# A change to a kernel

A Trainium2 kernel in raw Bass for eight cores. Each change is traced through the code before it is run; then its result is given, and at the end why.

## The inputs

The reference program's inputs, by name, type and shape, before any split over the cores:

~~~text
x: float32 [16, 256, 128]
ctx_512: float32 [16, 1601, 64]
g_xattn: float32 [1]
g_ffn: float32 [1]
L0_xattn_Wk: float32 [128, 128]
L0_xattn_bk: float32 [128]
L0_xattn_Wq: float32 [128, 128]
L0_xattn_bq: float32 [128]
L0_xattn_Wv: float32 [128, 128]
L0_xattn_bv: float32 [128]
L0_xattn_Wck: float32 [64, 128]
L0_xattn_bck: float32 [128]
L0_xattn_Wcq: float32 [128, 128]
L0_xattn_bcq: float32 [128]
L0_xattn_Wcv: float32 [64, 128]
L0_xattn_bcv: float32 [128]
L0_xattn_Wp: float32 [128, 128]
L0_xattn_bp: float32 [128]
L0_ffn_rw1: float32 [128, 512]
L0_ffn_rb1: float32 [512]
L0_ffn_rw2: float32 [512, 8]
L0_ffn_rb2: float32 [8]
L0_ffn_w1: float32 [8, 128, 512]
L0_ffn_b1: float32 [8, 512]
L0_ffn_w2: float32 [8, 512, 128]
L0_ffn_b2: float32 [8, 128]
~~~

## The kernel

This version passes the check below. Parts that the changes do not touch are left out, as marked.

~~~python
from contextlib import ExitStack
import concourse.bass as bass
from concourse import mybir
from concourse.alu_op_type import AluOpType as ALU
F32 = mybir.dt.float32
F32R = mybir.dt.float32r
BF16 = mybir.dt.bfloat16
U32 = mybir.dt.uint32
ACT = mybir.ActivationFunctionType
AX_X = mybir.AxisListType.X
CORES = 8
P = 128
T = 256
C = 128
H = 16
D = C // H
GROUP = 4
GROUPS = H // GROUP
# ... lines 19 to 26 left out
EARLY = 9
WARM_UP = 24
WARM_FROM, WARM_LAST = 28, 4
CROSS, SELF = 0, 1
def join_stats(nc, dve, stats, joined, mean, var_eps, joined_1, joined_2, eps_done, count):
    nc.vector.tensor_tensor(joined[:, :, 0:2], stats[:, :, 1:3], stats[:, :, 4:6], ALU.add)
    nc.vector.tensor_tensor(joined[:, :, 2], stats[:, :, 1], stats[:, :, 4], ALU.subtract).then_inc(joined_1, 1)
    dve.wait_ge(joined_1, count)
    nc.vector.tensor_scalar(mean, joined[:, :, 0], 0.5, None, ALU.mult)
    nc.vector.tensor_scalar(joined[:, :, 3], joined[:, :, 1], 1.0 / C, EPS, ALU.mult, ALU.add)
# ... lines 37 to 40 left out
def layer(nc, x, ctx_t, w, k_rows, gate_rows, out):
    B = x.shape[0]
# ... lines 43 to 46 left out
    KW = T + NCH * P
    STEPS = (NCH - 1) // PAIR + 2
    assert (NCH - 1) % PAIR == 0
    NG = B * GROUPS
    ALL = NG * STEPS
    PHASES, PER_GROUP = ALL // 2, STEPS // 2
# ... lines 53 to 59 left out
    BANKS = 3
    SUB = B * T // P
    E, HID = w["ffn_w"].shape[0], w["rw1"].shape[1]
    M, NE = HID // P, E + 1
    HALVED = 2
    SCORES = [(step, k) for step in range(ALL) for k in range(GROUP if step % STEPS < STEPS - 1 else 1)]
# ... lines 66 to 80 stand in the diff
            before -= 1
        return before
    def hidden_no(e, m, b):
        return b * HALVED * M + e * M + m if e < HALVED else B * HALVED * M + (e - HALVED) * M + m
    def parts_no(e, m, b):
        return b * M + m if e == 1 else B * M + (e - HALVED) * M + m
    UNITS = [("cross", qt, i, kc) for i in range(GROUP) for qt in range(2) for kc in range(QUARTERS)]
    OWN_UNITS = [("self", qt, i, 0) for qt in range(2) for i in (0, 2)]
    CROSS_UNITS, UNITS = UNITS, UNITS + OWN_UNITS
    NU = len(UNITS)
# ... lines 91 to 93 left out
    def unit_at(n, u):
        return (UNITS if n == 0 else MIXED_UNITS)[u]
    HEAD_UNITS = 2 * QUARTERS
    UNITS_AHEAD = [11, 8, 9, 8]
    assert len(UNITS_AHEAD) == PER_GROUP and sum(UNITS_AHEAD) == NU
# ... lines 99 to 104 stand in the diff
            first, last = (EARLY + (NU - EARLY) * t // (PER_GROUP - LEAD) for t in (p, p + 1))
        else:
            first, last = sum(UNITS_AHEAD[:pos]), sum(UNITS_AHEAD[:pos + 1])
        return n + 1, list(range(first, last)) if n + 1 < NG else []
    def slot(units, j):
        return units[len(units) * j // SLOTS:len(units) * (j + 1) // SLOTS]
    def turns_in_ring(n):
        return n < NG - 2
    def shift_in_ring(n):
        return n < NG - 1
    RING = [("unit", 0, u) for u in range(NU)] + [("shift", 0, 0)] + [("unit", 1, u) for u in range(EARLY)]
    for phase in range(PHASES):
        group, at = divmod(phase, PER_GROUP)
        n, units = ahead(phase)
        for j in range(SLOTS):
# ... lines 120 to 128 stand in the diff
        def psum(name, shape):
            return ctx.enter_context(nc.psum_tensor(name, shape, F32))
        def sem(name):
            return ctx.enter_context(nc.semaphore(name))
        wc = sb("wc", [P, 2 * C])
        wa = sb("wa", [P, w["wa"].shape[1]])
        wb = sb("wb", [P, w["wb"].shape[1]])
        wq, wk, wcq, bias = wa[:, 0:C], wa[:, C:2 * C], wa[:, 2 * C:3 * C], wa[:, 3 * C:3 * C + 3]
        wv, wp, bv_row, bp_row, gate_in = wb[:, 0:C], wb[:, C:2 * C], wb[:, 2 * C:3 * C], wb[:, 3 * C:4 * C], wb[:, 4 * C:4 * C + 1]
        gate, bp_gated = sb("gate", [P, 1]), sb("bp_gated", [P, C])
        ident_b = sb("ident_b", [P, P], BF16)
        mask_q = sb("mask_q", [P, P], BF16)
        ident, minus_half = sb("ident", [P, P]), sb("minus_half", [P, SUB])
        x_new = sb("x_new", [P, SUB, C])
        up_hi, up_lo = sb("up_hi", [P, NE, HID], F32R), sb("up_lo", [P, NE, HID], F32R)
        down_hi, down_lo = sb("down_hi", [P, E, M, C], F32R), sb("down_lo", [P, E, M, C], F32R)
# ... lines 145 to 150 left out
        x_in, xn, xn_t = sb("x_in", [P, SUB, C]), sb("xn", [P, SUB, C]), sb("xn_t", [P, B * T])
# ... lines 152 to 158 left out
        kx = sb("kx", [P, GROUPS, KW], F32R)
        KEY_PARTS, QUERY_PARTS = (0, 0, 1), (0, 1, 0)
        q = [sb(f"q{n}", [P, GROUP, 2, T], F32R) for n in range(QSLOTS)]
        v = [sb(f"v{b}", [P, NCH + 2, H, VW]) for b in range(B)]
        max_x, max_s = sb("max_x", [P, GROUP, 2, QUARTERS]), sb("max_s", [P, GROUP, 2])
        neg_max = sb("neg_max", [P, GROUP, 2, 2])
        shift = sb("shift", [P, GROUP * 36], F32R)
        shift_t = sb("shift_t", [P, P], F32R)
        q_rows, head_mask = sb("q_rows", [P, 2, T], F32R), sb("head_mask", [P, GROUP])
        probs = sb("probs", [P, 2, GROUP, PAIR * T])
        y_raw = xn[:, :, :].rearrange("p (s t) c -> p s (t c)", s=2)
        y_rec, y_scaled_sb = sb("y_rec", [P, 4 * GROUP]), sb("y_scaled_sb", [P, 4 * GROUP, D])
        y_tok, y_t = sb("y_tok", [P, B, 2, C]), sb("y_t", [P, T])
        w_raw = ctx_in[:, 0:w["ffn_w"].shape[2]]
        ps_s = psum("ps_s", [P, BANKS, 512])
        ps_a = psum("ps_a", [P, BANKS, 512])
        ps_y = psum("ps_y", [P, 2, T])
        ps_m = psum("ps_m", [P, 512])
# ... lines 177 to 182 left out
        probs_of = [probs[:, 0, :, :], probs[:, 1, :, :], k_flat[:, 0:GROUP * PAIR * T].rearrange("p (i n) -> p i n", i=GROUP)]
# ... lines 184 to 187 left out
        TR, HW = B * T, M * B * T
# ... lines 189 to 194 left out
        assert (NG - 1) % QSLOTS == 1
        hid_router, acc, rows_n, y = carve(k_flat, HW, TR, TR, TR)
        hid = [by_m(hid_router), by_m(probs_flat[:, 0:HW])]
        hid_hi = [by_m(q_flat[n][:, 0:HW]) for n in (0, 2)]
        x_hi, x_lo = carve(q_parts_flat, TR, TR)
        hid_lo_0, hid_lo_1 = carve(kx_flat[:, 0:(GROUPS - 1) * KW], HW, HW)
# ... lines 201 to 203 left out
        spread = [t.rearrange("p (e n) -> p e n", n=TR) for t in
                  carve(q_flat[(NG - 1) % QSLOTS].bitcast(F32), 2 * TR, 2 * TR) + carve(probs_flat[:, HW:2 * HW], 2 * TR, 2 * TR)]
        rows_n, y = (t.rearrange("p (t c) -> p t c", c=C) for t in (rows_n, y))
# ... lines 207 to 210 left out
        prob = prob.rearrange("p (k t) -> p k t", k=2)
        pick = pick.rearrange("p (k t e) -> p k t e", k=2, t=SUB)
        RING_H, RING_O = BANKS, BANKS + 1
        ps_h, ps_o = ps_a, ps_s
# ... lines 215 to 221 stand in the diff
        half_set, head_mask_set, ones_set, pads_set, v_ones_set = (
            sem("half_set"), sem("head_mask_set"), sem("ones_set"), sem("pads_set"), sem("v_ones_set"))
        y_zeroed, rows_zeroed = sem("y_zeroed"), sem("rows_zeroed")
        gate_set, bp_gated_set, x_plus_set = sem("gate_set"), sem("bp_gated_set"), sem("x_plus_set")
# ... lines 226 to 231 left out
        kx_in = [sem(f"kx{g}_in") for g in range(GROUPS)]
# ... lines 233 to 237 left out
        unit_ready, unit_reduced = sem("unit_ready"), sem("unit_reduced")
        neg_done, shift_hi, shift_lo = sem("neg_done"), sem("shift_hi"), sem("shift_lo")
        shift_ps, shift_t_done, shift_in = sem("shift_ps"), sem("shift_t_done"), sem("shift_in")
        scores_ready, exp_done, pv_done = sem("scores_ready"), sem("exp_done"), sem("pv_done")
        probs_masked = sem("probs_masked")
        y_copied, y_turned, y_rec_done, y_scaled, y_added = (
            sem("y_copied"), sem("y_turned"), sem("y_rec_done"), sem("y_scaled"), sem("y_added"))
        yt_ps, yt_done, out_ps = sem("yt_ps"), sem("yt_done"), sem("out_ps")
        w_loaded = sem("w_loaded")
        w_hi, w_split = sem("w_hi"), sem("w_split")
        x1_done = sem("x1_done")
# ... lines 249 to 251 left out
        rows_rstd_done, rows_n_done, turned = sem("rows_rstd_done"), sem("rows_n_done"), sem("turned")
        small_set = sem("small_set")
        ffn_gate_set = sem("ffn_gate_set")
        x_hi_done, x_lo_done = sem("x_hi_done"), sem("x_lo_done")
# ... lines 256 to 269 left out
        LATER_COLS = [slice(0, T)] + [slice(T + n * 512, T + min((n + 1) * 512, TC)) for n in range(NCK)]
# ... lines 271 to 278 left out
        def _(sp):
            def load_later_keys(g):
                rows = slice(g * GROUP * D, (g + 1) * GROUP * D)
                for a, part in enumerate(KEY_PARTS):
                    sp.dma_start(kx[a:P:4, g, 0:KEYS].bitcast(F32), k_rows[rows, part, :]).then_inc(kx_in[g], DMA)
            def load_keys(g, cols, done):
                rows = slice(g * GROUP * D, (g + 1) * GROUP * D)
                for a, part in enumerate(KEY_PARTS):
                    if done is kx_in[0] and a == 2 and cols.start == T:
# ... lines 288 to 290 left out
                    sp.dma_start(kx[a:P:4, g, cols].bitcast(F32), k_parts[rows, part, cols]).then_inc(done, DMA)
            def load_query_rows(n, kinds, done):
                b, g = divmod(n, GROUPS)
                rows = slice(g * GROUP * D, (g + 1) * GROUP * D)
                for a, part in enumerate(QUERY_PARTS):
                    sp.dma_start(q_rows[a:P:4, kinds, :].bitcast(F32), q_parts[rows, b, part, kinds, :].bitcast(F32)).then_inc(done, DMA)
            def load_queries(n):
                sp.wait_ge(spread_done, n)
                if n == 1:
                    sp.wait_ge(first_spread, GROUP)
                if n == GROUPS:
                    sp.wait_ge(later_lo, 1)
                load_query_rows(n, slice(0, 2), rows_in)
            def store_shift(n):
                sp.wait_ge(shift_t_done, n + 1)
                dst = q[n % QSLOTS][SHIFT:P:SHIFT_STEP, :, :, :].bitcast(F32).rearrange("p i s n -> p (i s n)")
                sp.dma_start(dst, shift_t[:, :].bitcast(F32)).then_inc(shift_in, DMA)
            def load_weights(e):
# ... lines 309 to 313 left out
                src = w["rw1"] if e == 0 else w["ffn_w"][e - 1]
                sp.dma_start(w_raw[:, 0:src.shape[1]], src).then_inc(w_loaded, DMA)
# ... lines 316 to 336 left out
            for n, cols in enumerate(LATER_COLS):
                sp.wait_ge(later_lo, n + 1)
                sp.dma_start(k_rows[:, :, cols], later_k[:, :, cols]).then_inc(later_k_stored, DMA)
            store_shift(0)
            for g in range(2, GROUPS):
# ... lines 342 to 344 left out
            for n in range(1, NG):
# ... lines 346 to 348 left out
                if 2 <= n <= GROUPS + 1:
                    sp.wait_ge(scores_ready, SCORES_UNTIL[STEPS * (n - 1)])
                    load_later_keys(n - 2)
                if n + 2 < NG:
                    load_queries(n + 2)
                load_weights(n)
            for e in range(NG, NE):
# ... lines 356 to 359 left out
            for j in range(E // 2):
                src = gate_rows[2 * j:2 * j + 2, :].rearrange("(a e) n -> a e n", a=1).broadcast_to([P, 2, TR])
                sp.dma_start(spread[j], src).then_inc(spread_in[j], DMA)
# ... lines 363 to 368 left out
        def _(pe):
            read_by = {}
            def after_read(bank, reader, count):
                if bank in read_by:
# ... lines 373 to 379 stand in the diff
                n, d = divmod(s, STEPS)
# ... lines 381 to 390 stand in the diff
                    if n < GROUPS:
                        pe.wait_ge(pads_set, 1)
                    pe.wait_ge(shift_in, (n + 1) * DMA)
                c, j = divmod(k, 2)
                out, q_n, heads = score_banks[score_bank(number)], q[n % QSLOTS], slice(2 * j, 2 * j + 2)
                k0 = T + (PAIR * d + c) * P
                if d < STEPS - 2 or (d == STEPS - 2 and c == 0):
                    chunk, rows = (kx[:, g, k0:k0 + P] if d < STEPS - 2 else kx[:, g, KW - P:KW]), q_n[:, heads, CROSS, :]
                elif d == STEPS - 2:
                    chunk, rows = kx[:, g, 0:P], q_n[:, heads, SELF, :]
# ... lines 401 to 419 stand in the diff
                    if u == 0:
                        pe.wait_ge(kx_in[0], 3 * DMA)
                    if u % HEAD_UNITS == 0 and u < GROUP * HEAD_UNITS:
                        pe.wait_ge(first_spread, u // HEAD_UNITS + 1)
                    if u == NU - GROUP:
# ... lines 425 to 427 left out
                elif u == 0:
                    pe.wait_ge(kx_in[g], (b + 1) * 3 * DMA)
                    pe.wait_ge(spread_done, n + 1)
                out, q_n = ring_bank("unit", n, u), q[n % QSLOTS]
                kind, qt, i, kc = unit_at(n, u)
                if kind == "cross":
                    width, k0 = (QW, T + kc * QW) if kc < QUARTERS - 1 else (LAST_W, KEYS - LAST_W)
                    mm = pe.matmul(out[:, 0:width], q_n[:, i, CROSS, qt * P:(qt + 1) * P], kx[:, g, k0:k0 + width],
                                   start=True, stop=True)
                else:
                    own = slice(qt * P, (qt + 1) * P)
                    both = out.rearrange("p (h n) -> p h n", n=T)
                    pe.matmul(both[:, :, own], ident_b[:, :], mask_q[:, :].unsqueeze(1).broadcast_to([P, 2, P]),
                              start=True, stop=False, skip_group_check=True)
                    for h in range(2):
                        mm = pe.matmul(both[:, h, 0:(qt + 1) * P], q_n[:, i + h, SELF, own], kx[:, g, 0:(qt + 1) * P],
                                       start=False, stop=(h == 1), skip_group_check=True)
                mm.then_inc(unit_ready, 1)
            def pv(s):
                n, d = divmod(s, STEPS)
                b, g = divmod(n, GROUPS)
                if d == 0:
                    if n > 0:
                        pe.wait_ge(y_copied, n)
                    else:
                        pe.wait_ge(y_zeroed, 1)
# ... lines 454 to 457 left out
                if d < STEPS - 2:
                    pe.wait_ge(exp_done, SCORES_UNTIL[s + 1])
                else:
                    pe.wait_ge(probs_masked, 2 * n + d - (STEPS - 2) + 1)
                for c in range(PAIR if d < STEPS - 1 else 1):
                    t = PAIR * d + c
                    for i in range(GROUP):
                        p_i, v_i, y_i = probs_at(s)[:, i, :], v[b][:, t, GROUP * g + i, :], ps_y[32 * i:32 * i + VW, :, :]
                        if t < NCH:
                            keys = P if t < NCH - 1 else TAIL
                            mm = pe.matmul(y_i[:, CROSS, :], v_i[0:keys, :], p_i[0:keys, c * T:(c + 1) * T],
                                           start=(t == 0), stop=(t == NCH - 1))
                        elif t == NCH:
                            mm = pe.matmul(y_i[:, SELF, :], v_i, p_i[:, T:2 * T], start=True, stop=False)
                        else:
                            mm = pe.matmul(y_i[:, SELF, P:T], v_i, p_i[:, 0:P], start=False, stop=True)
                mm.then_inc(pv_done, 1)
            def shift_job(n):
                pe.wait_ge(shift_lo, n + 1)
# ... lines 477 to 483 stand in the diff
            def turn_y(n):
                pe.wait_ge(y_copied, n + 1)
                if turns_in_ring(n):
                    bank = ring_bank("turn", n)
                else:
                    after_read("m", y_scaled, n + 1)
                    bank = ps_m
                for st in range(2):
                    for t in range(2):
                        at = (2 * st + t) * P
                        mm = pe.transpose(bank[:, at:at + P], y_raw[:, st, t * P:(t + 1) * P], ident[:, :])
# ... lines 495 to 508 stand in the diff
                k0, k1 = n * 512, min((n + 1) * 512, TC)
                pe.matmul(bank[:, 0:k1 - k0], wc[:, 0:C], ctx_in[:, k0:k1], start=True, stop=True).then_inc(ck_ps, 1)
            def cv_chunk(b, ch, name, bank):
                n, at = divmod(ch, 4)
                if at == 0:
                    after_read(name, cv_done, b * NCV + n + 1)
                keys = P if ch < NCH - 1 else TAIL
                mm = pe.matmul(bank[0:keys, at * C:(at + 1) * C], ctx_in[:, ch * P:ch * P + keys],
                               wc[:, C:2 * C], start=True, stop=True)
                if at == 3 or ch == NCH - 1:
                    mm.then_inc(cv_ps, 1)
            def qk_job(b, name, bank):
                after_read(name, *((qk_lo, 1) if b == 0 else (later_hi, 1)))
                tokens = xn_t[:, b * T:(b + 1) * T]
                pe.matmul(bank[:, 0:T], wq, tokens, start=True, stop=True)
# ... lines 524 to 537 stand in the diff
                    pe.wait_ge(silu_done, n - RING_H + 1)
                if e < HALVED and m == 0:
                    pe.wait_ge(x_hi_done, b + 1)
                if b == 0 and m == 0:
                    pe.wait_ge(w_split, e + 1)
                cols = slice(m * P, (m + 1) * P)
                rows = slice(b * T, (b + 1) * T) if e < HALVED else slice(0, TR)
                bank = ps_h[:, (n + 1) % RING_H, 0:rows.stop - rows.start]
                pe.matmul(bank, up_hi[:, e, cols], x_hi[:, rows], start=True, stop=False)
                pe.matmul(bank, up_lo[:, e, cols], x_hi[:, rows], start=False, stop=False)
                if e < HALVED and m == 0:
                    pe.wait_ge(x_lo_done, b + 1)
                pe.matmul(bank, up_hi[:, e, cols], x_lo[:, rows], start=False, stop=True).then_inc(up_ready, 1)
            def router_down(b, t):
                if b == 0 and t == 0:
                    pe.wait_ge(fb_in, DMA)
                    pe.wait_ge(y_copied, NG)
# ... lines 555 to 557 left out
                for m in range(M):
                    mm = pe.matmul(ps_t[:, t * E:(t + 1) * E], hid[0][:, m, t * P:(t + 1) * P],
                                   rw2_sb[:, m, :], start=(m == 0), stop=(m == M - 1))
                if t % 2 == 1:
                    mm.then_inc(logits_ps, 1)
            def down(e, m, b=0):
                pe.wait_ge(hid_hi_done, parts_no(e, m, b) + 1)
                if m == 0:
                    if e > RING_O:
                        pe.wait_ge(weighed_done, e - RING_O)
                    elif e == 1:
                        pe.wait_ge(exp_done, len(SCORES))
                rows = slice(b * T, (b + 1) * T) if e < HALVED else slice(0, TR)
                bank, hs = out_banks[(e - 1) % RING_O][:, rows], e % 2
                pe.matmul(bank, down_hi[:, e - 1, m, :], hid_hi[hs][:, m, rows], start=(m == 0), stop=False)
                pe.matmul(bank, down_lo[:, e - 1, m, :], hid_hi[hs][:, m, rows], start=False, stop=False)
                pe.wait_ge(hid_lo_done, parts_no(e, m, b) + 1)
                mm = pe.matmul(bank, down_hi[:, e - 1, m, :], hid_lo[hs][:, m, rows], start=False, stop=(m == M - 1))
                if m == M - 1 and (e >= HALVED or b == B - 1):
                    mm.then_inc(down_ready, 1)
            def transpose_gates():
                pe.wait_ge(gates_done, 1)
                for t in range(SUB):
                    mm = pe.transpose(ps_t[0:E, t * P:(t + 1) * P], gates[:, t, :], ident[:, :])
                mm.then_inc(gates_ps, 1)
            def turn_sum():
                pe.wait_ge(added, E - 2)
                for t in range(SUB):
                    rows = slice(t * P, (t + 1) * P)
                    mm = pe.transpose(ps_t[:, rows], acc[:, rows], ident[:, :])
                mm.then_inc(sum_ps, 1)
            def turn_last():
                pe.wait_ge(weighed_done, E - 1)
                for b in range(B):
                    pe.wait_ge(last_weighed, b + 1)
                    for t in range(2 * b, 2 * b + 2):
                        rows = slice(t * P, (t + 1) * P)
                        mm = pe.transpose(last_banks[b][:, (t - 2 * b) * P:(t - 2 * b + 1) * P], weighed[:, E % 2, rows], ident[:, :])
                    mm.then_inc(ffn_out_ps, 1)
            s_bank = [(("s", n), ps_s[:, n, :]) for n in range(BANKS)]
            a_bank = [(("a", n), ps_a[:, n, :]) for n in range(BANKS)]
            pe.wait_ge(idents_zero, 3)
            for _ in range(WARM_UP):
                pe.matmul(ps_m[:, :], mask_q[:, :], mask_q[:, :].unsqueeze(1).broadcast_to([P, 4, P]), start=True, stop=True)
            pe.wait_ge(idents_set, 2)
            pe.wait_ge(xn_done, 1)
            after_read("m", xnt_done, 1)
            for t in range(SUB):
                mm = pe.transpose(ps_m[:, t * P:(t + 1) * P], xn[:, t, :], ident[:, :])
            mm.then_inc(xnt_ps, 1)
            pe.wait_ge(xnt_done, 1)
            pe.wait_ge(wa_in, DMA)
            after_read(a_bank[1][0], cq_lo, 1)
# ... lines 611 to 616 left out
            for ch in range(NCH):
                cv_chunk(0, ch, *s_bank[ch // 4 % BANKS])
            pe.wait_ge(wb_in, DMA)
            after_read("m", v_done, 1)
# ... lines 621 to 626 stand in the diff
                    keep_warm()
                if u == LATER_AT[0]:
                    qk_job(1, *s_bank[NCV % BANKS])
                elif u in LATER_AT:
# ... lines 631 to 633 left out
                    ck_job(1, n - 1, *s_bank[(NCV + n) % BANKS])
                if u in CV_AT:
                    ch = CV_AT.index(u)
                    cv_chunk(1, ch, *s_bank[(CV_BANK + ch // 4) % BANKS])
            shift_job(0)
            for u in range(EARLY - GROUP):
                unit(1, u)
                keep_warm()
                for ch in range(len(CV_AT), NCH) if u == 2 else ():
                    cv_chunk(1, ch, *s_bank[(CV_BANK + ch // 4) % BANKS])
            for _ in range(WARM_LAST):
                keep_warm()
            for k in range(GROUP):
                scores(0, k)
                unit(1, EARLY - GROUP + k)
            for p in range(PHASES):
                n, units = ahead(p)
                done, at = divmod(p, PER_GROUP)
                for j in range(SLOTS):
                    for u in slot(units, j):
                        unit(n, u)
                    if at == 0 and j == TURN_AT and done > 0:
# ... lines 656 to 666 stand in the diff
                    scores(2 * p + 1 + j // GROUP, j % GROUP)
                if p in ROUTER_PHASES:
                    up(0, ROUTER_PHASES.index(p))
                if p > 0:
                    pv(2 * p)
                pv(2 * p + 1)
            up(0, RING_H - 1)
            turn_y(NG - 1)
            up(0, RING_H)
# ... lines 676 to 693 left out
            for e in range(HALVED, NE):
                for m in range(M):
                    if e < E:
                        up(e, m)
                    elif m < M - 1:
# ... lines 699 to 708 left out
        def _(act):
            def exp(s, k):
                if (s, k) not in SCORE_NO:
                    return
                number, d = SCORE_NO[s, k], s % STEPS
                if k == 0 and s in (2, 3):
                    act.wait_ge(pv_done, s - 1)
                elif k == 0 and s == 4:
                    act.wait_ge(first_own_in, 3 * DMA)
                    for g in range(GROUPS):
                        act.wait_ge(kx_in[g], 3 * DMA)
                elif k == 0 and s > 4:
                    act.wait_ge(pv_done, s - 2)
                act.wait_ge(scores_ready, number + 1)
                c, j = divmod(k, 2)
# ... lines 724 to 727 left out
                act.activation(out, score_banks[score_bank(number)].rearrange("p (i n) -> p i n", n=width), ACT.Exp,
                               scale=SCALE).then_inc(exp_done, 1)
            def copy_y(n):
                act.wait_ge(pv_done, STEPS * (n + 1))
                if n >= 1:
                    act.wait_ge(y_turned, n)
                act.activation(y_raw[:, :, :], ps_y[:, :, :], ACT.Copy).then_inc(y_copied, 1)
            def copy_heads(b):
# ... lines 736 to 748 stand in the diff
                act.activation(k_parts[:, 0, T + k0:T + k1].bitcast(F32R), bank[:, 0:k1 - k0], ACT.Copy).then_inc(ck_hi, 1)
            def cv(b, n, bank):
                act.wait_ge(cv_ps, b * NCV + n + 1)
                full = min(4 * n + 4, NCH - 1) - 4 * n
                a = None
                if full > 0:
                    a = act.activation(v[b][:, 4 * n:4 * n + full, :, 0:D],
                                       bank[:, 0:full * C].rearrange("p (a h d) -> p a h d", h=H, d=D), ACT.Copy)
                if 4 * n + 4 >= NCH:
                    a = act.activation(v[b][0:TAIL, NCH - 1, :, 0:D],
                                       bank[0:TAIL, full * C:(full + 1) * C].rearrange("p (h d) -> p h d", d=D), ACT.Copy)
# ... lines 760 to 767 left out
            def later_ck(n, bank):
                act.wait_ge(ck_ps, NCK + n)
                cols = LATER_COLS[n]
                act.activation(later_k[:, 1, cols], bank[:, 0:cols.stop - cols.start], ACT.Copy)
                act.activation(later_k[:, 0, cols].bitcast(F32R), bank[:, 0:cols.stop - cols.start], ACT.Copy).then_inc(later_hi, 1)
            def qk(bank):
                act.wait_ge(qk_ps, 1)
                act.activation(q_parts[:, 0, 0, SELF, :], bank[:, 0:T], ACT.Identity, bias=bias[:, 0:1])
# ... lines 776 to 782 stand in the diff
                n, rows = hidden_no(e, m, b), rows_of(e, b)
                act.wait_ge(up_ready, n + 1)
                if m == 0 and e == 2:
                    act.wait_ge(logits_ps, B)
                elif m == 0 and e > 2:
                    act.wait_ge(down_ready, e - 2)
                act.activation(hid[e % 2][:, m, rows], ps_h[:, (n + 1) % RING_H, 0:rows.stop - rows.start],
                               ACT.Silu, bias=up_b[:, e, m:m + 1]).then_inc(silu_done, 1)
            def hidden_hi(e, m, b=0):
                rows = rows_of(e, b)
                act.wait_ge(silu_done, hidden_no(e, m, b) + 1)
                act.activation(hid_hi[e % 2][:, m, rows], hid[e % 2][:, m, rows], ACT.Copy).then_inc(hid_hi_done, 1)
            def copy_gates_t():
                act.wait_ge(gates_ps, 1)
                act.activation(gates_t, ps_t[0:E, :], ACT.Copy).then_inc(gates_t_done, 1)
            s_bank, a_bank = [ps_s[:, n, :] for n in range(BANKS)], [ps_a[:, n, :] for n in range(BANKS)]
            act.wait_ge(xnt_ps, 1)
            act.activation(xn_t[:, :], ps_m[:, :], ACT.Copy).then_inc(xnt_done, 1)
# ... lines 801 to 811 left out
            for n in range(NCV):
                cv(0, n, s_bank[n % BANKS])
            later_qk(s_bank[NCV % BANKS])
            for n in range(1, len(LATER_COLS)):
                later_ck(n, s_bank[(NCV + n) % BANKS])
            for n in range(NCV - 1):
                cv(1, n, s_bank[(CV_BANK + n) % BANKS])
            shift_rows(0)
            cv(1, NCV - 1, s_bank[(CV_BANK + NCV - 1) % BANKS])
            act.wait_ge(later_k_stored, len(LATER_COLS) * DMA)
            for k in range(GROUP):
                exp(0, k)
            for p in range(PHASES):
                done, at = divmod(p, PER_GROUP)
                if at == 0 and done > 0:
                    copy_y(done - 1)
                for j in range(SLOTS):
                    exp(2 * p + 1 + j // GROUP, j % GROUP)
                    if at == 2 and j == SHIFT_AT and done + 1 < NG:
                        shift_rows(done + 1)
                    if done == GROUPS and at == 1 and j == GROUP - 1:
                        copy_heads(0)
                    if done == GROUPS + 1 and at == 1 and j == GROUP - 1:
                        rows_hi(0)
            act.wait_ge(pv_done, ALL - 2)
            silu(0, 0)
            copy_y(NG - 1)
            silu(0, 1)
            silu(0, 2)
            copy_heads(B - 1)
# ... lines 842 to 861 left out
            hidden_hi(E, M - 1)
        @block.vector
        def _(dve):
            def reduce_unit(n, u):
# ... lines 866 to 872 stand in the diff
                    out, src = max_s[:, i:i + 2, qt], src.rearrange("p (h n) -> p h n", n=T)[:, :, 0:(qt + 1) * P]
                nc.vector.tensor_reduce(out, src, AX_X, ALU.max).then_inc(unit_reduced, 1)
            def shift_parts(n):
                dve.wait_ge(unit_reduced, NU * (n + 1))
# ... lines 877 to 882 left out
                own = shift[:, :].rearrange("p (i x) -> p i x", i=GROUP)
                hi, lo = own[:, :, 0:4], own[:, :, 16:20]
                if n == 0:
                    dve.wait_ge(shift_zeroed, 1)
                nc.vector.tensor_copy(hi, flat).then_inc(shift_hi, 1)
                dve.wait_ge(shift_hi, n + 1)
                nc.vector.tensor_tensor(lo, flat, hi.bitcast(F32), ALU.subtract).then_inc(shift_lo, 1)
# ... lines 890 to 897 stand in the diff
                                        y_rec[:, :].unsqueeze(2).broadcast_to([P, 4 * GROUP, D]), ALU.mult).then_inc(y_scaled, 1)
                dve.wait_ge(y_scaled, n + 1)
                halves = y_scaled_sb[:, :, :].rearrange("p (s t i) d -> p s t (i d)", s=2, t=2)
                nc.vector.tensor_tensor(y_tok[:, b, :, g * GROUP * D:(g + 1) * GROUP * D], halves[:, CROSS, :, :],
                                        halves[:, SELF, :, :], ALU.add).then_inc(y_added, 1)
# ... lines 903 to 909 stand in the diff
                tiles = slice(2 * b, 2 * b + 2)
                dve.wait_ge(x1_done, b + 1)
                for t in range(2 * b, 2 * b + 2):
                    a = nc.vector.bn_stats(stats[:, t, :], x_new[:, t, :])
# ... lines 914 to 917 left out
            def scale_rows(b):
                dve.wait_ge(rows_rstd_done, b + 1)
                for g in range(GROUPS):
                    dve.wait_ge(kx_in[g], 3 * DMA)
                for t in range(2 * b, 2 * b + 2):
                    a = nc.vector.tensor_scalar(rows_n[:, t, :], x_new[:, t, :], mean[:, t:t + 1], rstd[:, t:t + 1],
                                                ALU.subtract, ALU.mult)
                a.then_inc(rows_n_done, 1)
# ... lines 926 to 932 stand in the diff
                dve.wait_ge(hid_hi_done, parts_no(e, m, b) + 1)
                hs = e % 2
                nc.vector.tensor_tensor(hid_lo[hs][:, m, rows], hid[hs][:, m, rows], hid_hi[hs][:, m, rows].bitcast(F32),
                                        ALU.subtract).then_inc(hid_lo_done, 1)
# ... lines 937 to 944 left out
            def weigh_last(b):
                rows = slice(b * T, (b + 1) * T)
# ... lines 947 to 949 left out
                nc.vector.scalar_tensor_tensor(weighed[:, E % 2, rows], out_banks[(E - 1) % RING_O][:, rows], b2_cols[:, E - 1:E],
                                               spread[(E - 1) // 2][:, (E - 1) % 2, rows], ALU.add, ALU.mult).then_inc(last_weighed, 1)
            def best_two():
                dve.wait_ge(logits_ps, B)
                nc.vector.tensor_tensor(logits[:, :, :], ps_t[:, 0:SUB * E].rearrange("p (t e) -> p t e", e=E),
                                        rb2_row.rearrange("p (a e) -> p a e", a=1).broadcast_to([P, SUB, E]),
# ... lines 956 to 962 left out
                nc.vector.tensor_tensor(diff, best[:, :, 0], best[:, :, 1], ALU.subtract).then_inc(diff_done, 1)
# ... lines 964 to 982 left out
            def add_sum():
                dve.wait_ge(sum_ps, 1)
                nc.vector.scalar_tensor_tensor(y, ps_t.rearrange("p (t c) -> p t c", c=C),
                                               ffn_gate[:, 0:1], x_new[:, :, :], ALU.mult, ALU.add).then_inc(sum_added, 1)
            def finish(b):
# ... lines 988 to 990 left out
                nc.vector.scalar_tensor_tensor(y[:, tiles, :], last_banks[b][:, 0:T].rearrange("p (t c) -> p t c", c=C),
                                               ffn_gate[:, 0:1], y[:, tiles, :], ALU.mult, ALU.add).then_inc(y_done, 1)
            def lo_part(out_lo, hi, src, bias_col):
                return nc.vector.scalar_tensor_tensor(out_lo, src, bias_col, hi, ALU.add, ALU.subtract)
            def ck(n, bank):
                dve.wait_ge(ck_hi, n + 1)
                k0, k1 = n * 512, min((n + 1) * 512, TC)
                nc.vector.tensor_tensor(k_parts[:, 1, T + k0:T + k1].bitcast(F32R), bank[:, 0:k1 - k0],
                                        k_parts[:, 0, T + k0:T + k1], ALU.subtract).then_inc(ck_lo, 1)
# ... lines 1000 to 1003 left out
            s_bank, a_bank = [ps_s[:, n, :] for n in range(BANKS)], [ps_a[:, n, :] for n in range(BANKS)]
            nc.vector.memset(wc[LAST_ROWS, :], 0.0).then_inc(rows_zeroed, 1)
            nc.vector.memset(ctx_in[LAST_ROWS, :], 0.0).then_inc(rows_zeroed, 1)
            nc.vector.memset(ps_y[:, :, :], 0.0).then_inc(y_zeroed, 1)
            nc.vector.memset(q_rows[:, :, :].bitcast(F32), 0.0).then_inc(q_rows_zeroed, 1)
            nc.vector.memset(shift[:, :].bitcast(F32), 0.0).then_inc(shift_zeroed, 1)
# ... lines 1010 to 1016 left out
            for t in range(SUB):
                a = nc.vector.tensor_scalar(xn[:, t, :], x_in[:, t, :], mean[:, t:t + 1], rstd[:, t:t + 1],
                                            ALU.subtract, ALU.mult)
# ... lines 1020 to 1029 left out
            for b in range(B):
                a = nc.vector.tensor_tensor(v[b][:, NCH:NCH + 2, :, 0:D],
                                            ps_m[:, b * 2 * C:(b + 1) * 2 * C].rearrange("p (t h d) -> p t h d", h=H, d=D),
                                            bv_row.rearrange("p (a h d) -> p a h d", a=1, d=D).broadcast_to([P, 2, H, D]), ALU.add)
# ... lines 1034 to 1036 left out
            for i in range(GROUP):
                nc.vector.tensor_scalar(q[0][:, i, CROSS, :], q_rows[:, CROSS, :].bitcast(F32), head_mask[:, i:i + 1], None,
                                        ALU.mult).then_inc(first_spread, 1)
            for u in range(NU):
# ... lines 1041 to 1045 left out
            for p in range(PHASES):
                done, at = divmod(p, PER_GROUP)
                n, units = ahead(p)
                for j in range(SLOTS):
                    for u in slot(units, j):
                        reduce_unit(n, u)
                    if at == 0 and j == TURN_AT and done > 0:
                        scale_y(done - 1)
                if NU - 1 in units:
                    shift_parts(n)
                if done == GROUPS and at == 1:
                    residual(0)
                if done == GROUPS and at == 2:
                    norm_rows(0)
                if done == GROUPS + 1 and at == 0:
                    scale_rows(0)
                if done == GROUPS + 1 and at == 1:
                    rows_lo(0)
            scale_y(NG - 1)
            residual(B - 1)
            norm_rows(1)
            for m in range(2):
                hidden_lo(1, m)
            scale_rows(1)
            for m in range(2, M):
                hidden_lo(1, m)
            rows_lo(1)
# ... lines 1073 to 1098 left out
        def _(pool):
            nc.gpsimd.memset(minus_half[:, :], -0.5).then_inc(half_set, 1)
            for m in (ident, ident_b):
# ... lines 1102 to 1104 left out
            for m in (ident, ident_b):
# ... lines 1106 to 1109 left out
            nc.gpsimd.affine_select(out=head_mask[:, :], in_=head_mask[:, :], compare_op=ALU.is_ge, fill=0.0, base=0,
                                    pattern=[[-HEAD_ROWS, GROUP]], channel_multiplier=1).then_inc(head_mask_set, 1)
            pool.wait_ge(head_mask_set, 2)
            nc.gpsimd.affine_select(out=head_mask[:, :], in_=head_mask[:, :], compare_op=ALU.is_ge, fill=0.0, base=HEAD_ROWS - 1,
                                    pattern=[[HEAD_ROWS, GROUP]], channel_multiplier=-1).then_inc(head_mask_set, 1)
# ... lines 1115 to 1122 left out
            for g in range(1, GROUPS):
                nc.gpsimd.memset(kx[:, g, 0:KEYS].bitcast(F32), 1.0).then_inc(ones_set, 1)
            pool.wait_ge(ones_set, GROUPS)
# ... lines 1126 to 1133 left out
            nc.gpsimd.tensor_tensor(x_in[:, :, :], x_in[:, :, :], bp_gated[:, :].unsqueeze(1).broadcast_to([P, SUB, C]),
                                    ALU.add).then_inc(x_plus_set, 1)
            def spread_queries(n):
# ... lines 1137 to 1143 left out
                for i in range(GROUP):
# ... lines 1145 to 1147 left out
            def mask_probs(n):
                for own in range(2):
                    s = STEPS * n + STEPS - 2 + own
                    pool.wait_ge(exp_done, SCORES_UNTIL[s + 1])
                    at = T * (1 - own)
                    tile = probs_at(s)[:, :, at:at + P]
                    nc.gpsimd.affine_select(out=tile, in_=tile, compare_op=ALU.is_ge, fill=0.0, base=0,
                                            pattern=[[0, GROUP], [1, P]], channel_multiplier=-1).then_inc(probs_masked, 1)
# ... lines 1156 to 1177 left out
            for n, cols in enumerate(LATER_COLS):
# ... lines 1179 to 1181 left out
                nc.gpsimd.tensor_tensor(later_k[:, 1, cols].bitcast(F32R), later_k[:, 1, cols], later_k[:, 0, cols],
                                        ALU.subtract).then_inc(later_lo, 1)
# ... lines 1184 to 1200 left out
def build(nc, a, out):
    B = a["x"].shape[0]
    gate_rows = nc.dram_tensor("gate_rows", [a["ffn_w"].shape[0], B * T], F32, kind="Internal").ap()
# ... lines 1204 to 1206 left out
def kernel(**inputs):
# ... lines 1208 to 1213 left out
    def rows(v):
# ... lines 1215 to 1242 left out
~~~

## The check

Each version is built for the chip and then run in the instruction-level simulator with its race detector on. The run must end, and the outputs must be finite and agree with the reference within bounds. A version can fail by a data race, a semaphore race, a deadlock, NaN or inf, wrong values, a read of memory that it has not written, or a refusal by the build. The simulator fills memory that was never written with NaN and refuses most reads of bytes that still belong to an earlier tile.

## Change 1, to the kernel above

~~~diff
--- before.py
+++ after.py
@@ -66,15 +66,11 @@
     SCORE_NO = {score: number for number, score in enumerate(SCORES)}
     SCORES_UNTIL = [SCORE_NO.get((step, 0), len(SCORES)) for step in range(ALL + 1)]
     WIDE_FROM = SCORES_UNTIL[ALL - 11]
-    SMALL_BANK = BANKS + 1
+    UNIT_BANKS = BANKS + 1
     def score_bank(number):
         if number >= WIDE_FROM:
             return (number - WIDE_FROM) % (BANKS + 1)
-        s, k = SCORES[number]
-        if k < BANKS:
-            return k
-        small = divmod((s - 1) // 2, PER_GROUP) in ((GROUPS, 1), (GROUPS + 1, 1))
-        return 0 if small else SMALL_BANK
+        return number % BANKS
     def bank_before(number):
         before = number - 1
         while score_bank(before) != score_bank(number):
@@ -99,6 +95,7 @@
     QSLOTS = 3
     SLOTS = 2 * GROUP
     TURN_AT, SHIFT_AT = 4, 2
+    HEADS_AT, PROJECT_AT, ROWS_AT = 1, 6, 2
     def ahead(p):
         n, pos = divmod(p + LEAD, PER_GROUP)
         if n == 0:
@@ -120,9 +117,14 @@
             RING += [("unit", n, u) for u in slot(units, j)]
             if at == 0 and j == TURN_AT and group > 0 and turns_in_ring(group - 1):
                 RING.append(("turn", group - 1, 0))
+            if group == GROUPS and at == 1 and j == HEADS_AT:
+                RING.append(("heads", 0, 0))
+            if group == GROUPS + 1 and at == 1 and j == ROWS_AT:
+                RING.append(("rows", 0, 0))
             if at == 2 and j == SHIFT_AT and group + 1 < NG and shift_in_ring(group + 1):
                 RING.append(("shift", group + 1, 0))
     RING_PLACE = {entry: k for k, entry in enumerate(RING)}
+    RING_LAST = [max(k for k in range(len(RING)) if k % UNIT_BANKS == bank) for bank in range(UNIT_BANKS)]
     with ExitStack() as ctx:
         def sb(name, shape, dt=F32):
             return ctx.enter_context(nc.sbuf_tensor(name, shape, dt))
@@ -215,7 +217,10 @@
         ps_t = ps_y[:, :, :].rearrange("p s t -> p (s t)")
         out_banks = [ps_o[:, n, :] for n in range(BANKS)] + [ps_m[:, :]]
         last_banks = [ps_o[:, 0, :], ps_o[:, 1, :]]
-        score_banks = [ps_s[:, n, :] for n in range(BANKS)] + [ps_a[:, 0, :], ps_m[:, :]]
+        score_banks = [ps_s[:, n, :] for n in range(BANKS)] + [ps_a[:, 0, :]]
+        unit_banks = [ps_a[:, n, :] for n in range(BANKS)] + [ps_m[:, :]]
+        def bank_of(kind, n, u=0):
+            return unit_banks[RING_PLACE[kind, n, u] % UNIT_BANKS] if (kind, n, u) in RING_PLACE else ps_m[:, :]
         wc_in, wa_in, wb_in, x_loaded = sem("wc_in"), sem("wa_in"), sem("wb_in"), sem("x_loaded")
         ctx_loaded = [sem(f"ctx{b}_loaded") for b in range(B)]
         idents_zero, idents_set, mask_set = sem("idents_zero"), sem("idents_set"), sem("mask_set")
@@ -373,7 +378,8 @@
                     pe.wait_ge(*read_by[bank])
                 read_by[bank] = (reader, count)
             def keep_warm():
-                pe.matmul(ps_m[:, :], ident_b[:, :], ident_b[:, :].unsqueeze(1).broadcast_to([P, 4, P]), start=True, stop=True)
+                pe.matmul(ps_y[:, :, :].rearrange("p s t -> p (s t)"), ident_b[:, :],
+                          ident_b[:, :].unsqueeze(1).broadcast_to([P, 4, P]), start=True, stop=True)
             def scores(s, k):
                 if (s, k) not in SCORE_NO:
                     return
@@ -381,10 +387,8 @@
                 g, number = n % GROUPS, SCORE_NO[s, k]
                 if number < BANKS:
                     pe.wait_ge(*read_by["s", number])
-                elif score_bank(number) == SMALL_BANK:
-                    after_read("m", exp_done, number + 1)
                 elif number == WIDE_FROM + BANKS:
-                    pe.wait_ge(unit_reduced, NU * NG)
+                    ring_read(RING_LAST[0])
                 else:
                     pe.wait_ge(exp_done, bank_before(number) + 1)
                 if d == 0 and k == 0:
@@ -401,19 +405,27 @@
                 else:
                     chunk, rows = kx[:, g, P:T], q_n[:, :, SELF, P:T]
                 pe.matmul(out, chunk, rows, start=True, stop=True).then_inc(scores_ready, 1)
+            def ring_read(place):
+                kind, n, u = RING[place]
+                if kind == "unit":
+                    pe.wait_ge(unit_reduced, NU * n + u + 1)
+                elif kind == "turn":
+                    pe.wait_ge(y_scaled, n + 1)
+                elif kind == "shift":
+                    pe.wait_ge(shift_t_done, n + 1)
+                elif kind == "heads":
+                    pe.wait_ge(x1_done, n + 1)
+                else:
+                    pe.wait_ge(x_lo_done, n + 1)
             def ring_bank(kind, n, u=0):
                 place = RING_PLACE[kind, n, u]
                 if place < BANKS:
                     pe.wait_ge(*read_by["a", place])
-                else:
-                    kind, n, u = RING[place - BANKS]
-                    if kind == "unit":
-                        pe.wait_ge(unit_reduced, NU * n + u + 1)
-                    elif kind == "turn":
-                        pe.wait_ge(y_scaled, n + 1)
-                    else:
-                        pe.wait_ge(shift_t_done, n + 1)
-                return ps_a[:, place % BANKS, :]
+                elif place == BANKS:
+                    pe.wait_ge(*read_by["m"])
+                else:
+                    ring_read(place - UNIT_BANKS)
+                return bank_of(kind, n, u)
             def unit(n, u):
                 b, g = divmod(n, GROUPS)
                 if n == 0:
@@ -477,7 +489,8 @@
                 if shift_in_ring(n):
                     bank = ring_bank("shift", n)
                 else:
-                    after_read("m", shift_t_done, n + 1)
+                    ring_read(RING_LAST[BANKS])
+                    read_by["m"] = (shift_t_done, n + 1)
                     bank = ps_m
                 pe.transpose(bank[:, 0:P], shift[:, 0:P].bitcast(F32),
                              ident[:, :]).then_inc(shift_ps, 1)
@@ -495,14 +508,18 @@
                 mm.then_inc(y_turned, 1)
             def turn_heads(b):
                 pe.wait_ge(y_added, GROUPS * (b + 1))
-                after_read("m", x1_done, b + 1)
+                if b == 0:
+                    bank = ring_bank("heads", b)
+                else:
+                    after_read("m", x1_done, b + 1)
+                    bank = ps_m
                 for t in range(2):
-                    mm = pe.transpose(ps_m[:, t * P:(t + 1) * P], y_tok[:, b, t, :], ident[:, :])
+                    mm = pe.transpose(bank[:, t * P:(t + 1) * P], y_tok[:, b, t, :], ident[:, :])
                 mm.then_inc(yt_ps, 1)
             def project(b):
                 pe.wait_ge(yt_done, b + 1)
                 for t in range(2):
-                    mm = pe.matmul(ps_m[:, T + t * C:T + (t + 1) * C], y_t[:, t * P:(t + 1) * P], wp, start=True, stop=True)
+                    mm = pe.matmul(bank_of("heads", b)[:, T + t * C:T + (t + 1) * C], y_t[:, t * P:(t + 1) * P], wp, start=True, stop=True)
                 mm.then_inc(out_ps, 1)
             def ck_job(b, n, name, bank):
                 after_read(name, *((ck_lo, n + 1) if b == 0 else (later_hi, n + 2)))
@@ -524,14 +541,18 @@
                 pe.matmul(bank[:, T:2 * T], wk, tokens, start=True, stop=True).then_inc(qk_ps, 1)
             def turn_rows(b):
                 pe.wait_ge(rows_n_done, b + 1)
-                after_read("m", x_lo_done, b + 1)
+                if b == 0:
+                    bank = ring_bank("rows", b)
+                else:
+                    after_read("m", x_lo_done, b + 1)
+                    bank = ps_m
                 for t in range(2):
-                    mm = pe.transpose(ps_m[:, t * P:(t + 1) * P], rows_n[:, 2 * b + t, :], ident[:, :])
+                    mm = pe.transpose(bank[:, t * P:(t + 1) * P], rows_n[:, 2 * b + t, :], ident[:, :])
                 mm.then_inc(turned, 1)
             def up(e, m, b=0):
                 n = hidden_no(e, m, b)
                 if n < RING_H - 1:
-                    pe.wait_ge(unit_reduced, NU * NG)
+                    ring_read(RING_LAST[(n + 1) % RING_H])
                 elif n == RING_H - 1:
                     pe.wait_ge(exp_done, len(SCORES))
                 else:
@@ -621,6 +642,7 @@
             for t in range(SUB):
                 mm = pe.matmul(ps_m[:, t * C:(t + 1) * C], xn_t[:, t * P:(t + 1) * P], wv, start=True, stop=True)
             mm.then_inc(v_ps, 1)
+            pe.wait_ge(y_zeroed, 1)
             for u in range(NU):
                 unit(0, u)
                 if u >= WARM_FROM:
@@ -656,11 +678,11 @@
                         turn_y(done - 1)
                     if at == 2 and j == SHIFT_AT and done + 1 < NG:
                         shift_job(done + 1)
-                    if done == GROUPS and at == 1 and j == 1:
+                    if done == GROUPS and at == 1 and j == HEADS_AT:
                         turn_heads(0)
-                    if done == GROUPS and at == 1 and j == 6:
+                    if done == GROUPS and at == 1 and j == PROJECT_AT:
                         project(0)
-                    if done == GROUPS + 1 and at == 1 and j == 2:
+                    if done == GROUPS + 1 and at == 1 and j == ROWS_AT:
                         turn_rows(0)
                     if p == 0 and j == GROUP:
                         pv(0)
@@ -736,13 +758,12 @@
                 act.wait_ge(yt_ps, b + 1)
                 if b > 0:
                     act.wait_ge(out_ps, b)
-                act.activation(y_t[:, :], ps_m[:, 0:T], ACT.Copy).then_inc(yt_done, 1)
+                act.activation(y_t[:, :], bank_of("heads", b)[:, 0:T], ACT.Copy).then_inc(yt_done, 1)
             def shift_rows(n):
                 act.wait_ge(shift_ps, n + 1)
                 if n > 0:
                     act.wait_ge(shift_in, n * DMA)
-                bank = ps_a[:, RING_PLACE["shift", n, 0] % BANKS, :] if shift_in_ring(n) else ps_m
-                act.activation(shift_t[:, :], bank[:, 0:P], ACT.Copy).then_inc(shift_t_done, 1)
+                act.activation(shift_t[:, :], bank_of("shift", n)[:, 0:P], ACT.Copy).then_inc(shift_t_done, 1)
             def ck(n, bank):
                 act.wait_ge(ck_ps, n + 1)
                 k0, k1 = n * 512, min((n + 1) * 512, TC)
@@ -776,7 +797,7 @@
                 act.activation(k_parts[:, 0, 0:T].bitcast(F32R), bank[:, T:2 * T], ACT.Identity, bias=bias[:, 1:2]).then_inc(qk_hi, 1)
             def rows_hi(b):
                 act.wait_ge(turned, b + 1)
-                act.activation(x_hi[:, b * T:(b + 1) * T], ps_m[:, 0:T], ACT.Copy).then_inc(x_hi_done, 1)
+                act.activation(x_hi[:, b * T:(b + 1) * T], bank_of("rows", b)[:, 0:T], ACT.Copy).then_inc(x_hi_done, 1)
             def rows_of(e, b):
                 return slice(b * T, (b + 1) * T) if e < HALVED else slice(0, TR)
             def silu(e, m, b=0):
@@ -866,7 +887,7 @@
                 number = NU * n + u
                 dve.wait_ge(unit_ready, number + 1)
                 kind, qt, i, kc = unit_at(n, u)
-                src = ps_a[:, RING_PLACE["unit", n, u] % BANKS, :]
+                src = bank_of("unit", n, u)
                 if kind == "cross":
                     out, src = max_x[:, i, qt, kc:kc + 1], src[:, 0:QW if kc < QUARTERS - 1 else LAST_W]
                 else:
@@ -890,8 +911,7 @@
             def scale_y(n):
                 b, g = divmod(n, GROUPS)
                 dve.wait_ge(y_turned, n + 1)
-                bank = ps_a[:, RING_PLACE["turn", n, 0] % BANKS, :] if turns_in_ring(n) else ps_m[:, :]
-                turned = bank.rearrange("p (a r) -> p a r", r=32)
+                turned = bank_of("turn", n).rearrange("p (a r) -> p a r", r=32)
                 nc.vector.reciprocal(y_rec[:, :], turned[:, :, D]).then_inc(y_rec_done, 1)
                 dve.wait_ge(y_rec_done, n + 1)
                 nc.vector.tensor_tensor(y_scaled_sb[:, :, :], turned[:, :, 0:D],
@@ -903,7 +923,7 @@
             def residual(b):
                 dve.wait_ge(out_ps, b + 1)
                 dve.wait_ge(x_plus_set, 1)
-                nc.vector.scalar_tensor_tensor(x_new[:, 2 * b:2 * b + 2, :], ps_m[:, T:2 * T].rearrange("p (t c) -> p t c", c=C),
+                nc.vector.scalar_tensor_tensor(x_new[:, 2 * b:2 * b + 2, :], bank_of("heads", b)[:, T:2 * T].rearrange("p (t c) -> p t c", c=C),
                                                gate[:, 0:1], x_in[:, 2 * b:2 * b + 2, :], ALU.mult, ALU.add
                                                ).then_inc(x1_done, 1)
             def norm_rows(b):
@@ -926,7 +946,7 @@
             def rows_lo(b):
                 dve.wait_ge(x_hi_done, b + 1)
                 cols = slice(b * T, (b + 1) * T)
-                nc.vector.tensor_tensor(x_lo[:, cols], ps_m[:, 0:T], x_hi[:, cols].bitcast(F32), ALU.subtract
+                nc.vector.tensor_tensor(x_lo[:, cols], bank_of("rows", b)[:, 0:T], x_hi[:, cols].bitcast(F32), ALU.subtract
                                         ).then_inc(x_lo_done, 1)
             def hidden_lo(e, m, b=0):
                 rows = slice(b * T, (b + 1) * T) if e < HALVED else slice(0, TR)
~~~

### Trace

1. Hunks in the diff's order.
- Scores: `SMALL_BANK` goes and `UNIT_BANKS = BANKS + 1` comes. `score_bank` becomes `number % BANKS`, so the fourth score leaves ps_m.
- Constants `HEADS_AT, PROJECT_AT, ROWS_AT = 1, 6, 2`.
- `RING` gains ("heads",0,0) and ("rows",0,0). `RING_LAST` is new.
- `score_banks` loses ps_m. `unit_banks` is ps_a[0..2] plus ps_m. `bank_of` is new.
- `keep_warm` writes ps_y instead of ps_m.
- `scores`: the small-bank wait goes; the wide wait becomes `ring_read(RING_LAST[0])`.
- `ring_read` and `ring_bank`: reuse distance is 4 instead of 3, with waits on x1_done and x_lo_done for the new kinds.
- `shift_job`: the out-of-ring case waits on `RING_LAST[BANKS]` and sets `read_by["m"]`.
- `turn_heads`, `project`, `turn_rows`: batch 0 moves to a ring bank.
- `up`: waits on `RING_LAST[(n + 1) % RING_H]`.
- PE stream: a y_zeroed wait before the first units; named slot positions.
- Readers `copy_heads`, `shift_rows`, `rows_hi`, `reduce_unit`, `scale_y`, `residual` and `rows_lo` use `bank_of`.

2. Sizes. `sum(UNITS_AHEAD) == NU` gives NU = 36 and PER_GROUP = 4, so STEPS // 2 = 4. T = 256 and SLOTS = 8. `SCORES_UNTIL` with STEPS = 8 gives 29 scores per group. The 16 batches of x over eight cores give B = 2 (SUB of four tiles), so NG = 8, PHASES = 32. The line setting LEAD is left out. `shift_parts` must precede `shift_job` at `at == 2`, which suggests LEAD = 2; later steps note where that matters.

3. Score banks. Number 3 takes bank 0 and waits for `exp_done` 1; number 4 takes bank 1 and waits for 2. Could the tighter ring of three block PE? Scores of step 2p+2 with k = 3 need exp(2p+2, 0), which waits for `pv_done` of 2p when s > 4. The pv of step 2p-1 was issued at the end of phase p-1, so 2p pvs are in the stream ahead. In phase 0, pv(0) sits at j == GROUP before step 2. That does not block.
At the switch, WIDE_FROM = SCORES_UNTIL[53] = 6*29 + 20 = 194. Number 194 takes bank 0, last held by 192; 195 takes bank 1, last 193; 196 takes bank 2, last 191. `bank_before` finds exactly those. Number 197 takes ps_a[0].

4. End of the ring. Entries: 288 units, 7 shifts (0 to 6), 6 turns (0 to 5), heads and rows, 303 in all, places 0 to 302. With LEAD = 2 the last four are units 32 to 35 of group 7: places 299, 300, 301, 302 in banks 3, 0, 1, 2. Score 197 waits for place 300, shift 7 for place 299 on ps_m, up(0,0) and up(0,1) for places 301 and 302 on ps_a[1] and ps_a[2]. Each wait names the bank it takes. After shift 7, `read_by["m"]` holds (shift_t_done, 8), which turn_y(6) waits on. This chain holds.

5. First trips of the ring. Places 0 to 2 wait on `read_by["a", place]`. Place 3 (unit 3 of group 0) takes ps_m and waits on `read_by["m"]`, set to (v_done, 1) just before the v matmuls. The DVE adds of v stand ahead of its unit reduces, so that wait is reachable; the line carrying the v_done increment is left out. Place 4 waits on place 0, `unit_reduced` 1. Place 36 is shift 0, in bank 0; place 40 waits on `shift_t_done` 1, which ACT gives after cv(1, NCV - 2), whose chunks are issued during the group 0 units.

6. `keep_warm` on ps_y. Is ps_y zeroed by DVE while PE writes it? `pe.wait_ge(y_zeroed, 1)` now precedes the first unit and hence every call. Later pv matmuls run on the same engine, and the PSUM page of the Trainium skill says PSUM writes by TensorE land in issue order; `start=(t == 0)` overwrites the values that pv needs. Rows outside VW hold finite identity products. This is ordered.

7. Turn and shift as middle entries. A turn at place t is read by `scale_y`, which DVE runs in the same slot j = 4 after that slot's reduces. A unit at t+4 waits on `y_scaled`, and DVE needs nothing newer than slot 4 to give it. Shift entries are read by ACT after exp(2p+1, 2), whose score PE issues in the same slot. Both release inside the slot loop.

8. Heads. Phase 17 is group 4, at = 1. With LEAD = 2 it has pos = 3 and 8 units, 28 to 35 of group 5, one per slot. Ring order: unit 28 (j 0), unit 29 (j 1), heads at place h, unit 30 at h+1 (j 2), unit 31 at h+2 (j 3), unit 32 at h+3 (j 4), unit 33 at h+4 (j 5). When does the heads bank come free? `ring_bank` for unit 33 calls `ring_read(place - UNIT_BANKS)`, that is RING[h], and runs `pe.wait_ge(x1_done, n + 1)` with n = 0.

9. Who gives `x1_done` 1? Only `residual(0)`, through `.then_inc(x1_done, 1)`, and it begins with `dve.wait_ge(out_ps, b + 1)`. `out_ps` 1 comes from `project(0)`, which PE issues at `j == PROJECT_AT`, slot 6. PE's own stream has unit 33 in slot 5, ahead of project(0). PE's wait therefore depends on an instruction later in the same stream.

10. Could another LEAD save it? The ring must give fewer than four units in slots 2 to 6 of phase 17, because units of slot 6 also precede project. `UNITS_AHEAD` entries are 8, 9 or 11, so `slot` gives at least one unit to each of those five slots. The group number there is 5 or 6, below NG, so the list is not empty. The cycle stands for any of these. Before the change heads used ps_m, outside the ring, so no unit waited on it.

11. A second loop at the same place: DVE runs `residual(0)` only after its slot loop has reduced all of phase 17's units, including unit 33, whose `unit_ready` PE has not given. Moving only project earlier would leave this cycle.

12. Rows. In phase 21 rows enters at j = 2. With one unit per slot, the fourth entry after it is the unit of slot 6, waiting for `x_lo_done` 1. `rows_lo(0)` stands after DVE's slot loop, so it waits behind that unit's reduce. The same kind of cycle follows later.

13. Weighing. The early ring, the score banks, ps_y and the ring's end are ordered in the printed lines, and no operand breaks an engine rule. The heads entry is certain on every schedule: PE waits in phase 17 at the fourth ring entry after heads for `x1_done`, while `project(0)` sits behind it. It comes before the rows cycle. The forecast is a deadlock.

Verdict before the run: it deadlocks (chance of passing: 2 in 100).

### Result

The version deadlocked.

~~~text
DeadlockException: Deadlock detected!
simulate(): machine quiescent with 48 timeline(s) still parked — deadlock:
  core 0 I-1420: parked on SemWait { wait: SyncWait { sync_type: semaphore, id: 178, ant_name: Some("x1_done"), wait_mode: sem_ge_imm, wait_value: Some(1), wait_reg: None }, receive_overhead_ns: 29 }
  core 0 I-164: parked on SemWait { wait: SyncWait { sync_type: semaphore, id: 161, ant_name: Some("shift_t_done"), wait_mode: sem_ge_imm, wait_value: Some(6), wait_reg: None }, receive_overhead_ns: 0 }
  core 0 I-2905: parked on SemWait { wait: SyncWait { sync_type: semaphore, id: 163, ant_name: Some("scores_ready"), wait_mode: sem_ge_imm, wait_value: Some(134), wait_reg: None }, receive_overhead_ns: 8 }
~~~

## Trying a fix

Steps 8, 9 and 11 found it. I-1420 is PE's wait for `x1_done` 1 at unit 33 in phase 17; ACT's `scores_ready` 134 is the score of the same slot 5, and SP's `shift_t_done` 6 is shift 5, one phase later. Step 12 names the rows twin.

~~~diff
--- before.py
+++ after.py
@@ -96,5 +96,5 @@
     SLOTS = 2 * GROUP
     TURN_AT, SHIFT_AT = 4, 2
-    HEADS_AT, PROJECT_AT, ROWS_AT = 1, 6, 2
+    HEADS_AT, PROJECT_AT, ROWS_AT = 1, 4, 2
     def ahead(p):
         n, pos = divmod(p + LEAD, PER_GROUP)
@@ -1072,14 +1072,14 @@
                     if at == 0 and j == TURN_AT and done > 0:
                         scale_y(done - 1)
+                    if done == GROUPS and at == 1 and j == PROJECT_AT:
+                        residual(0)
+                    if done == GROUPS + 1 and at == 1 and j == GROUP:
+                        rows_lo(0)
                 if NU - 1 in units:
                     shift_parts(n)
-                if done == GROUPS and at == 1:
-                    residual(0)
                 if done == GROUPS and at == 2:
                     norm_rows(0)
                 if done == GROUPS + 1 and at == 0:
                     scale_rows(0)
-                if done == GROUPS + 1 and at == 1:
-                    rows_lo(0)
             scale_y(NG - 1)
             residual(B - 1)
~~~

`copy_heads(0)` follows the exp of slot 3, so `project(0)` and `residual(0)` can finish in slot 4, before unit 33 in slot 5. `rows_lo(0)` in slot 4 likewise precedes the unit of slot 6. `residual(0)` now runs before `shift_parts(5)`, which shares no printed operand with it. The likely LEAD of 2 fits `scores_ready` 134. What remains is an ordering in left-out lines or a later fault in the ring's unreached end. Chance of passing: 86 in 100.

The patched version passed the check.

The run confirms that the patched version ends with right values and no race; it was not run on a chip. The patch cures the fault and keeps heads and rows in the ring. It gives up distance: `project(0)` moves from slot 6 to 4, and DVE holds its later reduces behind `residual(0)` and `rows_lo(0)`. The rows hunk was not tested alone. The LEAD of 2 is a reading of a left-out line, marked as likely.

## Why change 1 failed

The rule is from the code: an instruction that frees a bank must precede, on each engine, whatever depends on that bank's next owner. Here both `project(0)` on PE and `residual(0)` on DVE have to come before the fourth ring entry after heads. Before the change heads used ps_m, which no ring entry shared. A chip would hang too: the debugging page of the Trainium skill names unsatisfiable semaphore waits as a cause.

The trace in hindsight. The forecast was right. Steps 8 and 9 decided it, with step 11 finding the second loop through DVE. LEAD = 2 in step 2 rested on a left-out line; the message agrees with the stop in slot 5 that it gave, and step 10 made the verdict independent of it. The v_done increment in step 5 was left out as well. The failing run got past the early ring and up to phase 17; the rows cycle of step 12, the switch at score 194 and the ring's end lay beyond its stop. The patched version, where `rows_lo(0)` runs in slot 4, before the unit of slot 6, ran through all three and passed.

To carry over. When a job moves into a rotating ring of PSUM banks, find the ring entry that reuses its bank and check, in the stream of every engine that has a step on the way to the release, that the step comes earlier than anything that depends on that entry. Here those engines include PE, DVE and also ACT, whose `copy_heads(0)` already stood early enough.
